# A change to a kernel

A Trainium2 kernel in raw Bass for eight cores. Each change is traced through the code before it is run; then its result is given, and at the end why.

## The inputs

From the reference program:

~~~python
kernel_name = 'mk_flamingo_gated_d1_seqx_r2_7ab65c'
~~~

The reference program's inputs, by name, type and shape, before any split over the cores:

~~~text
x: float32 [4, 1024, 512]
ctx_1024: float32 [4, 2048, 512]
mask_BxS2_ik0: int32 [4, 2048]
g_xattn: float32 [1]
g_ffn: float32 [1]
L0_xattn_Wq: float32 [512, 512]
L0_xattn_bq: float32 [512]
L0_xattn_Wk: float32 [512, 512]
L0_xattn_bk: float32 [512]
L0_xattn_Wv: float32 [512, 512]
L0_xattn_bv: float32 [512]
L0_ffn_m1: float32 [512, 64]
L0_ffn_m2: float32 [64, 32, 64]
L0_ffn_mb: float32 [32, 64]
L0_ffn_w1: float32 [512, 32, 64]
L0_ffn_w2: float32 [64, 32, 512]
L0_ffn_b2: float32 [512]
~~~

## The kernel

This version passes the check below. Parts that the changes do not touch are left out, as marked.

~~~python
from collections import namedtuple
from contextlib import ExitStack
from math import prod
import concourse.bass as bass
from concourse import mybir
F32 = mybir.dt.float32
F16 = mybir.dt.float16
I32 = mybir.dt.int32
ACT = mybir.ActivationFunctionType
ALU = mybir.AluOpType
AX_X = mybir.AxisListType.X
P = 128
B, SQ, SKV, D, H = 4, 1024, 2048, 512, 16
# ... lines 14 to 19 left out
DFF = D1 * D2
# ... lines 21 to 23 left out
N = 512
BANKS = 8
HG = P // W
GROUPS = H // HG
CC = SKV // N
JT = SKV // P
ST = N // P
# ... lines 31 to 33 left out
ITEMS = HG * ST * CC
assert N * CORES == B * SQ
# ... lines 36 to 43 left out
for _g in range(2, GROUPS):
    _next = [item for c in range(CC) for item in chunk_items(_g, c)]
    LATER += _next[:LEAD] + [("turn", _g - 1)] + _next[LEAD:]
LATER += [("turn", GROUPS - 1)]
# ... lines 48 to 58 left out
AT_W = {"k": 24576, "v": 32768, "q": 40960}
AT_SPILL, AT_PAIR_H, AT_PAIR_L = 49152, 57344, 65536
AT_OUT_H, AT_MASK, AT_ONES = 73728, 86016, 90112
AT_PROBS = {(0, 0): AT_STAGE[1], (0, 1): AT_W["k"], (1, 0): AT_W["v"], (1, 1): AT_PAIR_H}
AT_SUMS = (AT_PAIR_L, AT_OUT_H)
def norm_statistics(dve, n, moments, stats, small, step):
# ... lines 65 to 69 left out
    dve.tensor_tensor(gap, stats[:, :, 1], stats[:, :, 4], ALU.subtract)
    dve.tensor_tensor(tmp, stats[:, :, 2], stats[:, :, 5], ALU.add).then_inc(step, 1)
    dve.wait_ge(step, base + 2)
    dve.tensor_scalar(mean, total, 0.5, None, ALU.mult)
    dve.tensor_tensor(inv, gap, gap, ALU.mult)
    dve.tensor_scalar(rstd, tmp, 1.0 / D, EPS, ALU.mult, ALU.add).then_inc(step, 1)
    dve.wait_ge(step, base + 3)
    dve.scalar_tensor_tensor(var_eps, inv, 0.25, rstd, ALU.mult, ALU.add).then_inc(step, 1)
def norm_scale(dve, n, small, sqrt_done, step, unit=1.0):
# ... lines 79 to 83 left out
    dve.tensor_tensor(tmp, inv, inv, ALU.mult).then_inc(step, 1)
    dve.wait_ge(step, base + 6)
    dve.tensor_tensor(rstd, tmp, var_eps, ALU.mult).then_inc(step, 1)
    dve.wait_ge(step, base + 7)
    dve.tensor_scalar(tmp, rstd, -0.5 * unit, 1.5 * unit, ALU.mult, ALU.add).then_inc(step, 1)
    dve.wait_ge(step, base + 8)
    dve.tensor_tensor(rstd, inv, tmp, ALU.mult).then_inc(step, 1)
# ... lines 91 to 100 left out
def project(nc, ctx, arena, ident, banks, x, ctxT, mask, WqT, WkT, WvT, bq, bk, stacks, V, maxima, neg_max, shift, shift_loaded, w1, w2,
            w_spilled, spill_stored, g_attn, g_ffn, gate):
    K, Q = stacks
# ... lines 104 to 110 left out
    STEPS = [("K", 0, m) for m in range(GROUPS)] + [("T", 0, k) for k in range(KT)]
    STEPS += [("Q", 0, m) for m in range(GROUPS)] + [("V", 0, s) for s in range(ST)]
    for kind, c in (("K", 1), ("V", 1), ("K", 2), ("K", 3), ("V", 2), ("V", 3)):
        STEPS += [(kind, c, at) for at in range(ST)]
    assert GROUPS == ST and CC == 4
# ... lines 116 to 122 left out
    _first = number("K", 1, 1)
# ... lines 124 to 130 left out
    def sb(name, shape, dt):
        return ctx.enter_context(nc.sbuf_tensor(name, shape, dt))
    def sem(name):
        return ctx.enter_context(nc.semaphore("p_" + name))
    stage = [carve(arena, AT_STAGE[i], (KT, N), F32) for i in range(STAGES)]
    w_pair = {n: carve(arena, AT_W[n], (2, KT, D), F16) for n in "kvq"}
    w_h, w_l = ({n: w_pair[n][:, i] for n in "kvq"} for i in range(2))
    pair_h = carve(arena, AT_PAIR_H, (2, KT, N), F16)
    pair_l = carve(arena, AT_PAIR_L, (2, KT, N), F16)
    out_h = carve(arena, AT_OUT_H, (3, GROUPS, N), F16)
    out_l = V[:, 3 * ST:, :].rearrange("p j d -> p (j d)").bitcast(F16).rearrange("p (i g n) -> p i g n", i=2, g=GROUPS)
# ... lines 142 to 146 left out
    ones_h = carve(arena, AT_ONES, (N,), F16)[0:H * CC]
# ... lines 148 to 182 left out
    ROW_DMAS = 2 + GROUPS
# ... lines 184 to 209 left out
    def sync(sp):
        srcs = {"k": WkT, "v": WvT, "q": WqT}
        def load(name, halves=range(2)):
            n = load_of[name]
            for half in halves:
# ... lines 215 to 217 left out
                elif name[0] == "c":
                    c = int(name[1])
                    src = ctxT[half * HALF * P:(half + 1) * HALF * P, c * N:(c + 1) * N].rearrange(
# ... lines 221 to 224 left out
        def store(out, kind, c):
            sp.wait_ge(lo_done, LOS[number(kind, c, GROUPS - 1)] + 1)
            hi, lo = out_h[:, hi_buffer(kind, c)], out_l[:, lo_buffer(kind, c)[0]]
            low_at, high_at = (LO, (HI0, HI1)) if kind == "K" else (HI1, (HI0, LO))
            def rows(at, src, stored):
                for h in range(HG):
                    to = out[at:at + W, h, c] if kind == "K" else out[at:at + W, :, h, :]
# ... lines 232 to 246 left out
        for n, g in enumerate((g_attn, g_ffn)):
            sp.dma_start(gate[:, 0, n:n + 1], g.partition_broadcast(P)).then_inc(gates_loaded, 16)
        sp.wait_ge(bank_filled, number("T", 0, KT - 1) + 1)
        load("c1")
        store(K, "K", 0)
# ... lines 252 to 257 left out
        sp.dma_start(K[ONE_ROW:ONE_ROW + 1].rearrange("o h c g t -> o (h c g t)"), ones_h[:]).then_inc(rows_stored, 16)
        sp.dma_start(Q[MASK_ROW:MASK_ROW + 1].rearrange("o g h t -> o (g h t)"), ones_h[0:H, :]).then_inc(rows_stored, 16)
        sp.wait_ge(spread_ready, 1)
        for g in range(GROUPS):
            sp.dma_start(K[MASK_ROW:MASK_ROW + 1, :, :, g, :], mask_b[0:HG, :]).then_inc(rows_stored, 16)
        for c in range(1, CC):
            store(K, "K", c)
        sp.wait_ge(turn_left, 1)
        sp.dma_start(Q[ONE_ROW:ONE_ROW + 1, 0].rearrange("o h t -> o (h t)"), shift[:, 0, :]).then_inc(shift_loaded, 16)
    def gpsimd(pool):
# ... lines 268 to 273 left out
        def split_lo_of(name):
            for half in range(2):
                pool.wait_ge(split_hi, hi_number(name, half) + 1)
                pool.tensor_tensor(part(split_to(name, pair_l, w_l), half), part(source(name), half),
                                   part(split_to(name, pair_h, w_h), half), ALU.subtract
# ... lines 279 to 287 left out
        def spill_split(n):
            pool.wait_ge(spill_hi, n + 1)
            to = spill_out(n)
            pool.tensor_tensor(to[:, 1], spill_place(n), to[:, 0], ALU.subtract).then_inc(spill_lo, 1)
# ... lines 292 to 307 left out
    def scalar(act):
        def split(name, halves=range(2)):
            if name == "c1":
                act.wait_ge(bank_filled, number("Q", 0, GROUPS - 1) + 1)
            elif name == "c2":
                act.wait_ge(bank_filled, number("V", 0, ST - 1) + 1)
            elif name == "c3":
                act.wait_ge(bank_filled, number("V", 1, ST - 1) + 1)
            for half in halves:
                wait_loaded(act, name, half)
                act.activation(part(split_to(name, pair_h, w_h), half), part(source(name), half), ACT.Copy
                               ).then_inc(split_hi, 1)
        def leave(n):
            kind, c, at = STEPS[n]
            bank = bank_of(n)
            if kind == "K" and c >= 2 and at == 0:
                act.wait_ge(high_stored[f"K{c - 2}"], HIGHS)
            if kind == "K" and c >= 2:
                act.wait_ge(set_filled, 2 * (sets_of(c - 2)[-1] + 1))
            act.wait_ge(bank_filled, n + 1)
            if kind == "V":
# ... lines 329 to 333 left out
                act.activation(V[:, c * ST + at, :], bank, ACT.Copy).then_inc(values_out, 1)
                return
            if kind == "K":
                ins = act.activation(out_h[:, hi_buffer(kind, c), at, :], bank, ACT.Identity, bias=bk_f[:, at:at + 1])
            elif kind == "Q":
                if at == 0:
                    act.wait_ge(bias_ready, 1)
                ins = act.activation(out_h[:, hi_buffer(kind, c), at, :], bank, ACT.Identity, bias=bq_s[:, at:at + 1])
            else:
                ins = act.activation(pair_h[:, PAIR["x"], at, :], bank, ACT.Copy)
            ins.then_inc(hi_done, 1)
        def spill_hi_of(n):
            act.wait_ge(spill_loaded[n % SPILL_RING], 16 * (n // SPILL_RING + 1))
            if n >= OUT_RING:
                act.wait_ge(spill_stored[n % OUT_RING], 16 * (n // OUT_RING))
            act.activation(spill_out(n)[:, 0], spill_place(n), ACT.Copy).then_inc(spill_hi, 1)
        act.wait_ge(ident_ready, 1)
        act.activation(warm[:], ident[:, 0:1], ACT.Sqrt)
        for half in range(2):
# ... lines 353 to 362 stand in the diff
                split("c1")
            if (kind, c, at) == ("V", 0, ST - 1):
                split("c2")
            if (kind, c, at) == ("V", 1, ST - 1):
                split("c3")
            if (kind, c, at) == ("K", 2, 0):
                act.wait_ge(gates_loaded, 16 * 2)
                act.activation(gate[:, 1, :], gate[:, 0, :], ACT.Tanh)
            if n in SPILL_STEPS:
                spill_hi_of(SPILL_STEPS.index(n))
    def vector(dve):
        def weight_lo(name, halves=range(2)):
            for half in halves:
                dve.wait_ge(split_hi, hi_number(name, half) + 1)
                dve.tensor_tensor(part(split_to(name, pair_l, w_l), half), part(source(name), half),
                                  part(split_to(name, pair_h, w_h), half), ALU.subtract).then_inc(split_lo[name], 1)
        def leave(n):
# ... lines 380 to 383 left out
            if kind in "KQ" and at == 0:
                before = lo_buffer(kind, c)[1]
                if before is not None:
                    dve.wait_ge(before, LOWS)
            dve.wait_ge(hi_done, LOS[n] + 1)
            if kind == "T":
                ins = dve.tensor_tensor(pair_l[:, PAIR["x"], at, :], bank, pair_h[:, PAIR["x"], at, :], ALU.subtract)
            else:
                bias = bk_f if kind == "K" else bq_s
                ins = dve.scalar_tensor_tensor(out_l[:, lo_buffer(kind, c)[0], at, :], bank, bias[:, at:at + 1],
                                               out_h[:, hi_buffer(kind, c), at, :], ALU.add, ALU.subtract)
            ins.then_inc(lo_done, 1)
        def maximum(i, h):
# ... lines 397 to 400 left out
            dve.tensor_tensor_reduce(out=bank, in0=bank, in1=mask_b[:, c * N:(c + 1) * N], scale=1.0, scalar=LOWEST,
# ... lines 402 to 411 left out
        def norm_rows():
# ... lines 413 to 420 left out
            for s in range(ST):
                last = dve.tensor_scalar(rows[:, s, :], rows[:, s, :], moments[:, 2, s:s + 1], small[:, 4, s:s + 1],
                                         ALU.subtract, ALU.mult)
# ... lines 424 to 429 left out
        dve.tensor_scalar(bq_s[:], bq_f[:], SCALE, None, ALU.mult).then_inc(bias_ready, 1)
        for n, (kind, c, at) in enumerate(STEPS):
            if n > 0:
                leave(n - 1)
            if (kind, at) == ("Q", 1):
                dve.wait_ge(spread_loaded, 16)
                dve.tensor_scalar(mask_b[:], mask_spread, MASKED, -MASKED, ALU.mult, ALU.add).then_inc(spread_ready, 1)
# ... lines 437 to 446 left out
    def tensor(pe):
        def weight(name, cols):
            return lambda k: (w_h[name][:, k, cols], w_l[name][:, k, cols])
        def moving(name, cols=slice(0, N)):
            return lambda k: (pair_h[:, PAIR[name], k, cols], pair_l[:, PAIR[name], k, cols])
# ... lines 452 to 456 left out
        def step(n):
            kind, c, at = STEPS[n]
            bank = bank_of(n)
            cols = slice(at * P, (at + 1) * P)
            if kind == "T":
# ... lines 462 to 464 left out
                for s in range(ST):
                    last = pe.transpose(bank[:, s * P:(s + 1) * P], source("x")[:, s, cols], ident[:])
# ... lines 467 to 471 left out
            left, right = {"K": (weight("k", cols), moving(f"c{c}")),
                           "V": (moving(f"c{c}", cols), weight("v", slice(0, D)))}[kind]
            for k in range(KT):
                if kind == "K" and at == 0 and k % HALF == 0:
# ... lines 476 to 483 left out
        def queries():
            def products(w, lo, last):
                for m in range(GROUPS):
                    n = number("Q", 0, m)
                    cols = slice(m * P, (m + 1) * P)
                    if w is w_h and not lo:
                        pe.wait_ge(lo_done, LOS[number("K", 0, m)] + 1)
                    for k in range(KT):
# ... lines 492 to 494 left out
                        ins = pe.matmul(bank_of(n), w["q"][:, k, cols], x[:, PAIR["x"], k, :],
# ... lines 496 to 503 left out
        def first_keys():
            groups = [slice(m * P, (m + 1) * P) for m in range(GROUPS)]
            def products(w, pair, half, start=False):
                for m, cols in enumerate(groups):
                    for k in range(half * HALF, (half + 1) * HALF):
                        pe.matmul(banks[:, m, :], w["k"][:, k, cols], pair[:, PAIR["c0"], k, :],
# ... lines 510 to 518 left out
            for m, cols in enumerate(groups):
                pair_product(pe, banks[:, m, :], weight("k", cols), moving("c0"), range(HALF, KT), start=False
                             ).then_inc(bank_filled, 1)
        def maxima_set(i):
            c, g, s = SETS[i]
            pe.wait_ge(hi_done, LOS[number("K", c, g)] + 1)
# ... lines 525 to 528 left out
            for h in range(HG):
# ... lines 530 to 533 left out
                rows = slice(h * W, (h + 1) * W)
                last = pe.matmul(banks[:, RING + h, :], out_h[rows, hi_buffer("Q", 0), g, s * P:(s + 1) * P],
                                 out_h[rows, hi_buffer("K", c), g, :], start=True, stop=True)
# ... lines 537 to 548 left out
    return Stage(sync, gpsimd, scalar, vector, tensor, {
        "bank_filled": bank_filled, "steps": len(STEPS), "values_out": values_out, "set_free": set_free,
        "rows_stored": rows_stored, "rows": 16 * ROW_DMAS, "high_stored": high_stored, "highs": HIGHS,
        "low_stored": low_stored, "lows": LOWS, "c3_split": split_lo["c3"]})
def attend(nc, ctx, arena, before, ident, banks, x, bv, stacks, V, maxima, neg_max, shift, shift_loaded, w_spilled, spill_stored,
           x_f, heads, den, gate, w1_h, w1_l, w2_h, w2_l, m1, m2, mb, m1_f, m1_h, m1_l, m2_f, m2_1, m2_2, m1_ready, m2_ready, bias_ready):
    K, Q = stacks
    PAIRS = JT // 2
    UNITS = GROUPS * PAIRS
    QUADS = UNITS // 2
    QUADS_OF = PAIRS // 2
    SCORES = 2 * HG
    SCORE_RING, SLOT_RING, SUM_BANK, O_BANK, DEN_BANK = 3, 2, 5, 6, 7
    SLOT_BANK = SCORE_RING
    LAST_RING = SCORE_RING + 1
    LAST_SCORE = SCORES * PAIRS * (GROUPS - 1)
    assert LAST_SCORE % SCORE_RING == 0
    SPREAD = PAIRS * (GROUPS - 1) - 1
    EVEN = len(LATER) - 1
    items_of = [list(range(EVEN * u // SPREAD, EVEN * (u + 1) // SPREAD)) if u < SPREAD else [] for u in range(UNITS)]
# ... lines 569 to 571 left out
    ZERO_AT, HI_AT = UNITS - 7, UNITS - 4
# ... lines 573 to 577 left out
    def sums_before(quad):
        return 3 * quad - (quad == QUADS)
    def pool_heads(g):
        return HG - 1 if g < GROUPS - 1 else HG // 2
    def sum_banks(g):
        return banks[:, SUM_BANK + 1 - (HG - pool_heads(g)):SUM_BANK + 1, :]
    def sb(name, shape, dt):
        return ctx.enter_context(nc.sbuf_tensor(name, shape, dt))
    def sem(name):
        return ctx.enter_context(nc.semaphore("a_" + name))
    probs = {at: carve(arena, AT_PROBS[at], (HG, N), F32) for at in AT_PROBS}
    quad_sum = [carve(arena, at, (HG, N), F32) for at in AT_SUMS]
    selector = carve(arena, AT_ONES, (GROUPS, W), F32)
# ... lines 591 to 611 left out
    exp_done = sem("exp_done")
# ... lines 613 to 616 left out
    den_done = sem("den_done")
    den_copied = sem("den_copied")
    o_copied = sem("o_copied")
# ... lines 620 to 622 left out
    def sync(sp):
# ... lines 624 to 626 left out
        def load_weight(to, part, w, groups_done):
            if groups_done > 0:
                sp.wait_ge(exp_done, SCORES * PAIRS * groups_done)
            pieces, _, _, cols = w_spilled.shape
            to = to.rearrange("p k (m f) c -> p (k m) f c", f=cols // N)
            for f in range(cols // N):
                src = w_spilled[w * pieces // 2:(w + 1) * pieces // 2, :, part, f * N:(f + 1) * N]
                sp.dma_start(to[:, :, f, :], src.rearrange("n p c -> p n c")).then_inc(w_loaded, 16)
        sp.dma_start(mb_f[:], mb.rearrange("o (p c) -> (o p) c", p=P)).then_inc(mb_loaded, 16)
        sp.wait_ge(before["rows_stored"], before["rows"])
        sp.wait_ge(before["set_free"], HG * len(SETS))
        for name in ("Q0", "K3"):
            sp.wait_ge(before["high_stored"][name], before["highs"])
# ... lines 640 to 643 left out
        for at in (0, DL):
# ... lines 645 to 651 left out
        sp.wait_ge(exp_done, SCORES * PAIRS * (GROUPS - 1))
        for at in (0, DL):
# ... lines 654 to 656 left out
        for i, at in enumerate((BIAS_HI, BIAS_LO)):
# ... lines 658 to 661 left out
    def gpsimd(pool):
        pool.wait_ge(before["bank_filled"], before["steps"])
        pool.wait_ge(before["set_free"], HG * len(SETS))
        for name in ("K2", "K3"):
            pool.wait_ge(before["high_stored"][name], before["highs"])
        for quad in range(QUADS):
            total, own = quad_sum[quad % 2], pool_heads(quad // QUADS_OF)
            if quad >= 2:
                pool.wait_ge(den_done, quad - 1)
            pool.wait_ge(exp_done, SCORES * (2 * quad + 1))
            pool.tensor_tensor(total[:, 0:own], probs[0, 0][:, 0:own], probs[0, 1][:, 0:own], ALU.add
                               ).then_inc(pool_summed, 1)
            pool.wait_ge(exp_done, SCORES * (2 * quad + 1) + HG)
            pool.wait_ge(pool_summed, 3 * quad + 1)
            pool.tensor_tensor(total[:, 0:own], total[:, 0:own], probs[1, 0][:, 0:own], ALU.add
                               ).then_inc(pool_summed, 1)
            if quad < QUADS - 1:
                pool.wait_ge(exp_done, SCORES * (2 * quad + 2))
                pool.wait_ge(pool_summed, 3 * quad + 2)
                pool.tensor_tensor(total[:, 0:own], total[:, 0:own], probs[1, 1][:, 0:own], ALU.add
                                   ).then_inc(pool_summed, 1)
            if quad == RESIDUAL_AT[0] - 1:
                pool.wait_ge(bv_loaded, 16)
                pool.tensor_scalar(bv_f[:], bv_f[:], gate[:, 1, 0:1], None, ALU.mult).then_inc(bv_scaled, 1)
            if quad in RESIDUAL_AT:
                pool.wait_ge(x_loaded, 16)
                pool.wait_ge(bv_scaled, 1)
                rows = x_f[:, RESIDUAL_AT.index(quad), :]
                pool.tensor_tensor(rows, rows, bv_f[:], ALU.add)
            if quad == M1_AT[1]:
                pool.wait_ge(m1_hi, 1)
                pool.tensor_tensor(m1_l[:], m1_f[:], m1_h[:], ALU.subtract).then_inc(m1_ready, 1)
        pool.wait_ge(exp_done, SCORES * UNITS)
        pool.wait_ge(pool_summed, 3 * QUADS - 1)
        pool.wait_ge(m2_loaded, 16 * 2)
        pool.wait_ge(m2_hi, 1)
        rows = slice(DL, 2 * DL)
# ... lines 699 to 707 stand in the diff
            for q in range(SCORES):
                jj, h = divmod(q, HG)
                if h == 0 and u >= 2:
                    act.wait_ge(pv_done, 2 * (u - 2) + jj + 1)
                    act.wait_ge(pool_summed, 3 * (quad - 1) + (2 + jj if u % 2 else 1))
                    act.wait_ge(dve_summed, 2 * (u - 2) + jj + 1)
                act.wait_ge(scores_ready, SCORES * u + q + 1)
                act.activation(probs[u % 2, jj][:, h, :], banks[:, score_bank(SCORES * u + q), :], ACT.Exp
                               ).then_inc(exp_done, 1)
            if u == PAIRS:
                for stored in spill_stored:
                    act.wait_ge(stored, 16 * w_spilled.shape[0] // len(spill_stored))
            if u % PAIRS == 0 and u > 0:
                copy_o(u // PAIRS - 1)
            if u == 0:
                act.wait_ge(mb_loaded, 16)
                act.activation(mb_h[:, 0, :], mb_f[:], ACT.Copy).then_inc(mb_hi, 1)
            if u == M1_AT[0]:
                act.wait_ge(m1_loaded, 16 * 2)
                act.activation(m1_h[:], m1_f[:], ACT.Copy).then_inc(m1_hi, 1)
# ... lines 728 to 736 stand in the diff
            bank = banks[:, SLOT_BANK + n % SLOT_RING, :]
            dve.wait_ge(slot_filled, n + 1)
            if kind == "turn":
                dve.tensor_copy(shift[:, g, :], bank[0:HG * ST, 0:P]).then_inc(slot_free, 1)
                return
            _, _, c, h, s = LATER[n]
            column = item_column(h, s, c)
            dve.tensor_reduce(maxima[:, g, column:column + 1], bank, AX_X, ALU.max).then_inc(slot_free, 1)
            if LATER[n] == chunk_items(g, CC - 1)[-1]:
                dve.wait_ge(slot_free, n + 1)
                dve.tensor_reduce(neg_max[:, 0:HG * ST], maxima[:, g, :].rearrange("p (r c) -> p r c", c=CC),
                                  AX_X, ALU.max, negate=True).then_inc(neg_max_ready, 1)
        def add(u, jj):
            g, p = divmod(u, PAIRS)
            total, terms = sum_banks(g), probs[u % 2, jj][:, pool_heads(g):HG, :]
            dve.wait_ge(exp_done, SCORES * u + HG * (jj + 1))
# ... lines 753 to 759 left out
        def copy_sum(g):
            dve.wait_ge(dve_summed, 2 * PAIRS * (g + 1) - (g == GROUPS - 1))
            if g > 0:
                dve.wait_ge(den_done, QUADS_OF * g)
            dve.tensor_copy(quad_sum[g % 2][:, pool_heads(g):HG, :], sum_banks(g)).then_inc(sum_copied, 1)
        dve.wait_ge(before["rows_stored"], before["rows"])
        dve.memset(selector[:], 0.0).then_inc(zeros_ready, 1)
        dve.wait_ge(zeros_ready, 1)
        for g in range(GROUPS):
            dve.memset(selector[:, g, g:g + 1], 1.0).then_inc(selector_ready, 1)
        for u in range(UNITS):
# ... lines 771 to 780 left out
            if u == ZERO_AT:
                dve.wait_ge(exp_done, SCORES * PAIRS * (GROUPS - 1))
                dve.memset(m2_2[0:DL, :], 0.0).then_inc(m2_zeros, 1)
                dve.wait_ge(mb_hi, 1)
                dve.tensor_tensor(mb_h[:, 1, :], mb_f[:], mb_h[:, 0, :], ALU.subtract).then_inc(mb_lo, 1)
# ... lines 786 to 788 left out
        add(UNITS - 1, 0)
        copy_sum(GROUPS - 1)
    def tensor(pe):
        def stacked(name):
            pe.wait_ge(before["high_stored"][name], before["highs"])
            pe.wait_ge(before["low_stored"][name], before["lows"])
        def slot(n):
# ... lines 796 to 799 left out
            elif n == 0:
                pe.wait_ge(before["values_out"], JT)
                pe.wait_ge(before["set_free"], HG * (len(SETS) - 1) + 1)
# ... lines 803 to 808 left out
            pe.matmul(bank, Q[0:ONE_ROW, g, h, s * P:(s + 1) * P], K[0:ONE_ROW, h, c, g, :],
                      start=True, stop=True).then_inc(slot_filled, 1)
        def scores(u, q):
            g, p = divmod(u, PAIRS)
            jj, h = divmod(q, HG)
            j, n = 2 * p + jj, SCORES * u + q
            if n == 0:
                pe.wait_ge(before["rows_stored"], before["rows"])
                stacked("Q0")
            if g == 0 and q == 0 and j % ST == 0:
                stacked(f"K{j // ST}")
            if p == 0 and q == 0:
                pe.wait_ge(shift_loaded, 16 * (g + 1))
            if n < SCORE_RING:
                pe.wait_ge(before["values_out"], JT - ST + n + 1)
            if n >= LAST_SCORE + LAST_RING:
                pe.wait_ge(exp_done, n - LAST_RING + 1)
            elif n >= LAST_SCORE + SCORE_RING:
                pe.wait_ge(slot_free, len(LATER))
            elif n >= SCORE_RING:
                pe.wait_ge(exp_done, n - SCORE_RING + 1)
            pe.matmul(banks[:, score_bank(n), :], K[0:ROWS, h, j // ST, g, j % ST * P:(j % ST + 1) * P], Q[0:ROWS, g, h, :],
                      start=True, stop=True).then_inc(scores_ready, 1)
        def values(u, jj):
            g, p = divmod(u, PAIRS)
            pe.wait_ge(exp_done, SCORES * u + HG * (jj + 1))
            if u == 0 and jj == 0:
                pe.wait_ge(before["values_out"], JT)
                pe.wait_ge(before["set_free"], HG * len(SETS))
            if p == 0 and jj == 0 and g > 0:
                pe.wait_ge(o_copied, g)
            for h in range(HG):
                last = pe.matmul(banks[h * W:(h + 1) * W, O_BANK, :], V[:, 2 * p + jj, g * P + h * W:g * P + (h + 1) * W],
                                 probs[u % 2, jj][:, h, :], start=(p == 0 and jj == 0), stop=(p == PAIRS - 1 and jj == 1))
            last.then_inc(pv_done, 1)
        def sum_keys(g, terms, heads_of, start, stop):
            for h in heads_of:
                last = pe.matmul(banks[h * W:(h + 1) * W, DEN_BANK, :], selector[:, g, :], terms[:, h, :],
                                 start=start, stop=stop)
            return last
        def denominators(quad):
            g = quad // QUADS_OF
            if quad == 0:
                pe.wait_ge(selector_ready, GROUPS)
            pe.wait_ge(pool_summed, sums_before(quad + 1))
            last = sum_keys(g, quad_sum[quad % 2], range(pool_heads(g)), quad == 0, False)
            if quad % QUADS_OF == QUADS_OF - 1:
                pe.wait_ge(sum_copied, g + 1)
                last = sum_keys(g, quad_sum[g % 2], range(pool_heads(g), HG), g == 0, False)
            last.then_inc(den_done, 1)
        for u in range(UNITS):
            todo = items_of[u]
            for q in range(SCORES):
                scores(u, q)
                if u == SPREAD and q == TURN_AT:
                    slot(EVEN)
                elif u < SPREAD:
                    for n in todo[len(todo) * q // SCORES:len(todo) * (q + 1) // SCORES]:
                        slot(n)
                if q % HG == VALUES_AT and u > 0:
                    values(u - 1, q // HG)
            if u % 2 and u > 1:
# ... lines 871 to 878 stand in the diff
def ffn(nc, ctx, arena, before, ident, banks, stacks, V, x_f, heads, den, gate, m1_h, m1_l, m2_1, m2_2, m1_ready, m2_ready, bias_ready, b2,
        w1_h, w1_l, w2_h, w2_l, out):
    QT = DFF // N
    ITEMS = ST * QT
    GB = N // D2
    RT = N // P
    AT_XT, AT_LR, PREPS = 0, 1, 2
    PREP_BANK, Y_BANK = 7, 6
    MIDS, MID_BANK, BEHIND = 4, 2, 3
    TURN_BANK = MID_BANK
    TURNS, LAST = 4, ITEMS - 1
    DEN_BANK, WARM_TURNS, SPLIT_TURNS = [0] + [5] * (ST - 1), 32, 5
    ROWS_BANK = [PREP_BANK, 1]
    STEPS = 9
    HEADS_BANK = [PREP_BANK, 4] + [PREP_BANK] * (ST - 2)
    def sb(name, shape, dt):
        return ctx.enter_context(nc.sbuf_tensor(name, shape, dt))
    def sem(name):
        return ctx.enter_context(nc.semaphore("f_" + name))
    x1 = V[:, 2 * QT:2 * QT + ST, :]
    scale = sb("scale", [P, ST * H], F32)
    xn = V[:, 2 * QT + ST:2 * QT + 2 * ST, :]
    K, Q = stacks
    xT_h, xT_l = (K[:, i, :, GROUPS - 1, :] for i in range(2, 4))
    lr_h = carve(arena, AT_PROBS[0, 0], (N,), F16)
    lr_l = carve(arena, AT_PROBS[0, 0] + 1024, (N,), F16)
    peak = sb("peak", [P, 2, GB], F32)
    goes_on = carve(arena, AT_PROBS[0, 0] + 2048, (N,), F32)
    is_peak = carve(arena, AT_PROBS[0, 1], (2, N), F32)
    count = carve(arena, AT_PROBS[0, 1] + 4096, (2, N), F32)
    act_pair = carve(arena, AT_PROBS[1, 0], (2, 2, N), F16)
    act_f = carve(arena, AT_PROBS[1, 0] + 4096, (2, N), F32)
    aT = carve(arena, AT_PROBS[1, 1], (TURNS, 2 * RT, P), F16)
    result = carve(arena, AT_SUMS[0] + 4096, (2, D), F32)
    b2_f = carve(arena, AT_SUMS[0], (D,), F32)
    b2_g = carve(arena, AT_SUMS[0] + 2048, (D,), F32)
# ... lines 915 to 918 left out
    b2_loaded = sem("b2_loaded")
    zeros_ready = sem("zeros_ready")
    eps_ready = sem("eps_ready")
    b2_ready = sem("b2_ready")
# ... lines 923 to 926 left out
    prep_free = sem("prep_free")
    den_turned = sem("den_turned")
    inverted = sem("inverted")
    x1_done = sem("x1_done")
    ln_step = sem("f_ln_step")
    sqrt_done = sem("f_sqrt_done")
    biased = sem("biased")
    logits_filled = sem("logits_filled")
    mid_filled = sem("mid_filled")
    w2_done = sem("w2_done")
    peak_done = sem("peak_done")
    is_peak_done = sem("is_peak_done")
# ... lines 939 to 944 stand in the diff
    last_high = sem("last_high")
    last_low = sem("last_low")
    result_ready = sem("result_ready")
    result_stored = [sem(f"result_stored{i}") for i in range(2)]
    def part(tensor, half):
        return tensor[:, half * HALF:(half + 1) * HALF]
    def prep_number(s, kind):
        return PREPS * s + kind + 1
    def sync(sp):
        sp.wait_ge(before["den_done"], before["sums"] - 2)
        sp.dma_start(b2_f[:], b2.partition_broadcast(P)).then_inc(b2_loaded, 16)
        def store(s):
            sp.wait_ge(result_ready, s + 1)
            sp.dma_start(out[s * P:(s + 1) * P, :], result[:, s % 2, :]).then_inc(result_stored[s % 2], 16)
        for u in range(LAST):
            sp.wait_ge(low_done, u + 1)
            if u >= TURNS:
                sp.wait_ge(w2_done, u - TURNS + 1)
            sp.dma_start_transpose(aT[:, u % TURNS], act_pair[:, u % 2].rearrange("p i n -> p (i n)")).then_inc(turned[u % TURNS], 16)
            if u % QT == QT - 2 and u >= QT:
                store(u // QT - 1)
        store(ST - 1)
# ... lines 967 to 980 stand in the diff
            act.activation(small[:, 3, s:s + 1], small[:, 2, s:s + 1], ACT.Sqrt, bias=eps[:]).then_inc(sqrt_done, 1)
        def xT_hi(s):
            act.wait_ge(prep_filled, prep_number(s, AT_XT) + 1)
            act.activation(xT_h[:, :, s * P:(s + 1) * P], banks[:, PREP_BANK, :].rearrange("p (k t) -> p k t", t=P), ACT.Copy
                           ).then_inc(prep_hi, 1)
        def first_hi():
            for half in range(2):
                act.wait_ge(prep_filled, half + 1)
                act.activation(part(xT_h, half)[:, :, 0:P], banks[:, ROWS_BANK[half], 0:HALF * P].rearrange("p (k t) -> p k t", t=P),
                               ACT.Copy).then_inc(prep_hi, 1)
        def lr_hi(s):
            act.wait_ge(prep_filled, prep_number(s, AT_LR) + 1)
            act.activation(lr_h[:, s * P:(s + 1) * P], banks[:, PREP_BANK, 0:P], ACT.Copy).then_inc(prep_hi, 1)
        def high(u):
            act.wait_ge(act_done, u + 1)
# ... lines 996 to 1001 stand in the diff
            act.activation(aT[:, LAST % TURNS, 0:RT].rearrange("p f t -> p (f t)"), banks[:, TURN_BANK, :], ACT.Relu
                           ).then_inc(last_high, 1)
        act.wait_ge(eps_ready, 1)
        root(0)
        first_hi()
        lr_hi(0)
        for u in range(ITEMS):
            s, q = divmod(u, QT)
            if u < LAST:
                high(u)
            if u == 0:
                root(1)
# ... lines 1014 to 1024 left out
    def vector(dve):
        def preset():
            dve.wait_ge(before["pv_done"], before["values"] - 3)
            dve.wait_ge(before["pool_summed"], before["pool_sums"])
# ... lines 1029 to 1033 left out
        def denominators(tiles):
            dve.wait_ge(den_turned, tiles[-1] + 1)
            cols = slice(tiles[0] * H, (tiles[-1] + 1) * H)
            dve.reciprocal(scale[:, cols], banks[:, DEN_BANK[tiles[0]], cols]).then_inc(inverted, len(tiles))
        def scaled_heads(s):
            bank = banks[:, HEADS_BANK[s], :]
            dve.wait_ge(heads_turned, s + 1)
            dve.wait_ge(inverted, s + 1)
            dve.tensor_tensor(xn[:, s, :].rearrange("p (h w) -> p h w", w=W), bank.rearrange("p (h w) -> p h w", w=W),
                              scale[:, s * H:(s + 1) * H].unsqueeze(2).to_broadcast([P, H, W]), ALU.mult).then_inc(heads_left, 1)
        def residual(s):
            dve.wait_ge(heads_left, s + 1)
            dve.scalar_tensor_tensor(x1[:, s, :], xn[:, s, :], gate[:, 1, 0:1], x_f[:, s, :], ALU.mult, ALU.add).then_inc(x1_done, 1)
            dve.wait_ge(x1_done, s + 1)
            dve.bn_stats(stats[:, s, :], x1[:, s, :]).then_inc(ln_step, 1)
        def statistics(s):
# ... lines 1050 to 1052 left out
            dve.tensor_scalar(gap, even_mean, odd_mean, 0.5, ALU.subtract, ALU.mult)
            dve.tensor_scalar(moments[:, 2, s:s + 1], even_mean, odd_mean, 0.5, ALU.add, ALU.mult)
            dve.tensor_scalar(sq, even_sq, odd_sq, 1.0 / D, ALU.add, ALU.mult).then_inc(ln_step, 1)
            dve.wait_ge(ln_step, STEPS * s + 2)
            dve.scalar_tensor_tensor(var, gap, gap, sq, ALU.mult, ALU.add).then_inc(ln_step, 1)
            dve.wait_ge(ln_step, STEPS * s + 3)
            dve.tensor_scalar(var_eps, var, EPS, None, ALU.add).then_inc(ln_step, 1)
        def norm(s):
# ... lines 1061 to 1064 left out
            dve.scalar_tensor_tensor(tmp, inv, inv, var_eps, ALU.mult, ALU.mult).then_inc(ln_step, 1)
            dve.wait_ge(ln_step, STEPS * s + 6)
            dve.tensor_scalar(tmp, tmp, -0.5, 1.5, ALU.mult, ALU.add).then_inc(ln_step, 1)
            dve.wait_ge(ln_step, STEPS * s + 7)
            dve.tensor_tensor(rstd, inv, tmp, ALU.mult).then_inc(ln_step, 1)
            dve.wait_ge(ln_step, STEPS * s + 8)
            dve.tensor_scalar(xn[:, s, :], x1[:, s, :], moments[:, 2, s:s + 1], rstd, ALU.subtract, ALU.mult).then_inc(ln_step, 1)
        def xT_lo(s):
            dve.wait_ge(prep_hi, prep_number(s, AT_XT) + 1)
            dve.tensor_tensor(xT_l[:, :, s * P:(s + 1) * P], banks[:, PREP_BANK, :].rearrange("p (k t) -> p k t", t=P),
                              xT_h[:, :, s * P:(s + 1) * P], ALU.subtract).then_inc(prep_free, 1)
        def first_lo():
            for half in range(2):
                dve.wait_ge(prep_hi, half + 1)
                dve.tensor_tensor(part(xT_l, half)[:, :, 0:P], banks[:, ROWS_BANK[half], 0:HALF * P].rearrange("p (k t) -> p k t", t=P),
                                  part(xT_h, half)[:, :, 0:P], ALU.subtract).then_inc(prep_free, 1)
        def lr_lo(s):
            dve.wait_ge(prep_hi, prep_number(s, AT_LR) + 1)
# ... lines 1083 to 1092 stand in the diff
                                     aT[:, LAST % TURNS, 0:RT].rearrange("p f t -> p (f t)"), ALU.max, ALU.subtract
                                     ).then_inc(last_low, 1)
        def finish(u):
            if u < 0 or u % QT != QT - 1:
                return
            s = u // QT
            dve.wait_ge(w2_done, u + 1)
            dve.wait_ge(biased, s + 1)
            if s >= 2:
                dve.wait_ge(result_stored[s % 2], 16 * (s // 2))
            dve.scalar_tensor_tensor(result[:, s % 2, :], banks[:, Y_BANK, :], gate[:, 1, 1:2], x1[:, s, :],
                                     ALU.mult, ALU.add).then_inc(result_ready, 1)
        def mask(u):
            par = u % 2
            logits = banks[:, par, :].rearrange("p (g d) -> p g d", d=D2)
            dve.wait_ge(logits_filled, u + 1)
            dve.tensor_reduce(peak[:, par, :], logits, AX_X, ALU.max).then_inc(peak_done, 1)
            dve.wait_ge(peak_done, u + 1)
            dve.tensor_tensor(is_peak[:, par, :].rearrange("p (g d) -> p g d", d=D2), logits,
                              peak[:, par, :].unsqueeze(2).to_broadcast([P, GB, D2]), ALU.is_equal
                              ).then_inc(is_peak_done, 1)
            dve.wait_ge(is_peak_done, u + 1)
            dve.tensor_tensor_scan(count[:, par, :], goes_on[:], is_peak[:, par, :], 0.0, ALU.mult, ALU.add
                                   ).then_inc(count_done, 1)
# ... lines 1117 to 1122 stand in the diff
        denominators(range(1))
        scaled_heads(0)
        residual(0)
        statistics(0)
        norm(0)
        denominators(range(1, ST))
        first_lo()
        scaled_heads(1)
        dve.wait_ge(zeros_ready, 3)
        lr_lo(0)
        residual(1)
        mask(0)
        for u in range(ITEMS):
            s, q = divmod(u, QT)
            activations(u)
            if u == 0:
                statistics(1)
            if u == 2:
                lr_lo(1)
# ... lines 1142 to 1155 stand in the diff
                    scaled_heads(s + 1)
                    residual(s + 1)
                    statistics(s + 1)
                if q == 1:
                    norm(s + 1)
                if q == 2:
                    xT_lo(s + 1)
        low_last()
        for u in range(ITEMS - BEHIND, ITEMS):
            finish(u)
    def tensor(pe):
        bank = banks[:, PREP_BANK, :]
        def turn_den(s):
            pe.matmul(banks[:, DEN_BANK[s], s * H:(s + 1) * H], den[:, s * P:(s + 1) * P],
                      ident[:].rearrange("p (h w) -> p w h", w=W)[:, 0:GROUPS, :], start=True, stop=True
                      ).then_inc(den_turned, 1)
        def turn_heads(s):
            if s > 1:
                pe.wait_ge(prep_free, prep_number(s, 0))
            for g in range(GROUPS):
                last = pe.transpose(banks[:, HEADS_BANK[s], g * P:(g + 1) * P], heads[:, g, s * P:(s + 1) * P], ident[:])
# ... lines 1177 to 1187 left out
        def controller(s):
            rows = slice(s * P, (s + 1) * P)
# ... lines 1190 to 1195 left out
        def logits(u):
            s, q = divmod(u, QT)
            rows, cols = slice(s * P, (s + 1) * P), slice(q * N, (q + 1) * N)
# ... lines 1199 to 1203 left out
            pe.matmul(banks[:, u % 2, :], lr_l[:, rows], m2_2[:, cols], start=False, stop=True).then_inc(logits_filled, 1)
        def first(u, tiles=range(KT)):
            s, q = divmod(u, QT)
            rows = slice(s * P, (s + 1) * P)
            if u >= MIDS and tiles[0] == 0:
                pe.wait_ge(act_done, u - MIDS + 1)
            if u == HEADS_BANK[1] - MID_BANK:
                pe.wait_ge(heads_left, 2)
            pair_product(pe, banks[:, MID_BANK + u % MIDS, :], lambda k: (xT_h[:, k, rows], xT_l[:, k, rows]),
                         lambda k: (w1_h[:, k, q, :], w1_l[:, k, q, :]), tiles, start=(tiles[0] == 0), stop=(tiles[-1] == KT - 1)
                         ).then_inc(mid_filled, 1)
        def turn_last():
            pe.wait_ge(act_done, LAST + 1)
            for a in range(RT):
                last = pe.transpose(banks[:, TURN_BANK, a * P:(a + 1) * P], act_f[:, LAST % 2, a * P:(a + 1) * P], ident[:])
            last.then_inc(last_turned, 1)
        def second(u):
            if u < 0:
                return
            s, q = divmod(u, QT)
            if u == LAST:
                pe.wait_ge(last_low, 1)
            else:
                pe.wait_ge(turned[u % TURNS], 16 * (u // TURNS + 1))
            if q == 0 and s > 0:
                pe.wait_ge(result_ready, s)
            pair_product(pe, banks[:, Y_BANK, :], lambda a: (aT[:, u % TURNS, a, :], aT[:, u % TURNS, RT + a, :]),
# ... lines 1231 to 1239 stand in the diff
        for n in range(WARM_TURNS):
            pe.transpose(banks[:, Y_BANK, 0:P], ident[:], ident[:])
        turn_rows(0)
        for n in range(SPLIT_TURNS):
            pe.transpose(banks[:, Y_BANK, 0:P], ident[:], ident[:])
        pe.wait_ge(m1_ready, 1)
        controller(0)
        pe.wait_ge(before["w_loaded"], 16 * 8)
        first(0, range(HALF))
        pe.wait_ge(m2_ready, 2)
        pe.wait_ge(bias_ready, 16 * 2)
        logits(0)
        first(0, range(HALF, KT))
        for u in range(ITEMS):
            s, q = divmod(u, QT)
# ... lines 1255 to 1271 left out
        second(LAST - 2)
        turn_last()
        second(LAST - 1)
        second(LAST)
    return Stage(sync, gpsimd, scalar, vector, tensor, {})
def build(nc, x, ctxT, mask, g_attn, g_ffn, WqT, bq, WkT, bk, WvT, bv, m1, m2, mb, w1, w2, b2, out):
    with ExitStack() as ctx:
        def sb(name, shape, dt):
            return ctx.enter_context(nc.sbuf_tensor(name, shape, dt))
        ident = sb("ident", [P, P], F32)
        banks = ctx.enter_context(nc.psum_tensor("banks", [P, BANKS, N], F32))
        shift_loaded = ctx.enter_context(nc.semaphore("shift_loaded"))
        K = sb("K_stack", [P, HG, CC, GROUPS, N], F16)
        Q = sb("Q_stack", [P, GROUPS, HG, N], F16)
        V = sb("V", [P, JT, D], F32)
        maxima = sb("maxima", [P, GROUPS, ITEMS], F32)
        neg_max = sb("neg_max", [P, P], F32)
        shift = sb("shift", [HG * ST, GROUPS, P], F16)
        w_spilled = nc.dram_tensor("w_spilled", (2 * KT * 2, P, 2, DFF // 2), F16).ap()
        spill_stored = [ctx.enter_context(nc.semaphore(f"spill_stored{i}")) for i in range(4)]
        gate = sb("gate", [P, 2, 2], F32)
        arena = sb("arena", [P, ARENA // 2], F16)
        projected = project(nc, ctx, arena, ident, banks, x, ctxT, mask, WqT, WkT, WvT, bq, bk, (K, Q), V, maxima, neg_max, shift,
                            shift_loaded, w1, w2, w_spilled, spill_stored, g_attn, g_ffn, gate)
        x_f = carve(arena, AT_SPILL, (ST, D), F32)
        heads = carve(arena, AT_W["q"], (GROUPS, N), F32)
        den = carve(arena, AT_OUT_H + 8192, (N,), F32)
# ... lines 1299 to 1303 left out
        m2_1 = K[:, 0, :, GROUPS - 1, :]
        m1_ready, m2_ready, bias_ready = (ctx.enter_context(nc.semaphore(name)) for name in ("m1_ready", "m2_ready", "bias_ready"))
        w1_l = carve(arena, AT_STAGE[0], (KT, DFF // N, N), F16)
        w1_h, w2_h, w2_l = (K[:, :, :, g, :] for g in range(3))
        attended = attend(nc, ctx, arena, projected.sems, ident, banks, x, bv, (K, Q), V, maxima, neg_max, shift, shift_loaded,
                          w_spilled, spill_stored, x_f, heads, den, gate, w1_h, w1_l, w2_h, w2_l, m1, m2, mb, m1_f, m1_h, m1_l,
                          m2_f, m2_1, m2_2, m1_ready, m2_ready, bias_ready)
        fed = ffn(nc, ctx, arena, attended.sems, ident, banks, (K, Q), V, x_f, heads, den, gate, m1_h, m1_l, m2_1, m2_2,
                  m1_ready, m2_ready, bias_ready, b2, w1_h, w1_l, w2_h, w2_l, out)
# ... lines 1313 to 1338 left out
def kernel(x, ctx_1024, mask_BxS2_ik0, g_xattn, g_ffn, L0_xattn_Wq, L0_xattn_bq, L0_xattn_Wk, L0_xattn_bk,
# ... lines 1340 to 1362 left out
    rows = a(x).reshape(CORES, N, D)
    ctxT = a(ctx_1024).transpose(0, 2, 1)
    masks = a(mask_BxS2_ik0)[:, None, :].repeat(H, axis=1).reshape(B, H * CC, N)
    per_core = []
    for core in range(CORES):
# ... lines 1368 to 1372 left out
    out = nc.dram_tensor("out_x", (N, D), _mybir.dt.float32, kind="ExternalOutput").ap()
# ... lines 1374 to 1376 left out
~~~

## The check

Each version is built for the chip and then run in the instruction-level simulator with its race detector on. The run must end, and the outputs must be finite and agree with the reference within bounds. A version can fail by a data race, a semaphore race, a deadlock, NaN or inf, wrong values, a read of memory that it has not written, or a refusal by the build. The simulator fills memory that was never written with NaN and refuses most reads of bytes that still belong to an earlier tile.

## Change 1, to the kernel above

~~~diff
--- before.py
+++ after.py
@@ -353,10 +353,11 @@
             split("k", [half])
             split("c0", [half])
         norm_root(act, 0, small, sqrt_done, ln_step)
-        split("q")
         act.wait_ge(consts_loaded, 16 * 2)
         for n, (kind, c, at) in enumerate(STEPS):
             leave(n)
+            if (kind, c) == ("K", 0) and at < 2:
+                split("q", [at])
             if (kind, at) == ("T", KT - 1):
                 split("v")
             if (kind, at) == ("Q", GROUPS - 1):
@@ -699,9 +700,13 @@
         by_n = lambda t: t[rows, :].rearrange("p (q n) -> p q n", n=N)
         pool.tensor_tensor(m2_1[rows], by_n(m2_f), by_n(m2_2), ALU.subtract).then_inc(m2_ready, 1)
     def scalar(act):
-        def copy_o(g):
+        def copy_o(g, pieces=(slice(0, N),)):
             act.wait_ge(pv_done, 2 * PAIRS * (g + 1))
-            act.activation(heads[:, g, :], banks[:, O_BANK, :], ACT.Copy).then_inc(o_copied, 1)
+            for cols in pieces:
+                act.activation(heads[:, g, cols], banks[:, O_BANK, cols], ACT.Copy).then_inc(o_copied, 1)
+        def copy_den(cols):
+            act.wait_ge(den_done, QUADS + 1)
+            act.activation(den[:, cols], banks[:, DEN_BANK, cols], ACT.Copy).then_inc(den_copied, 1)
         act.wait_ge(before["c3_split"], 2)
         for u in range(UNITS):
             quad = u // 2
@@ -728,9 +733,9 @@
         act.wait_ge(m2_loaded, 16 * 2)
         act.activation(m2_1[0:DL], m2_f[0:DL, :].rearrange("p (q n) -> p q n", n=N), ACT.Copy).then_inc(m2_ready, 1)
         act.activation(warm[:], ident[:, 0:1], ACT.Sqrt)
-        copy_o(GROUPS - 1)
-        act.wait_ge(den_done, QUADS + 1)
-        act.activation(den[:], banks[:, DEN_BANK, :], ACT.Copy).then_inc(den_copied, 1)
+        copy_den(slice(0, P))
+        copy_o(GROUPS - 1, (slice(0, P), slice(P, N)))
+        copy_den(slice(P, N))
     def vector(dve):
         def slot(n):
             kind, g = LATER[n][:2]
@@ -871,8 +876,9 @@
                 denominators(u // 2 - 1)
         values(UNITS - 1, 0)
         denominators(QUADS - 1)
+        pe.wait_ge(exp_done, SCORES * UNITS)
+        sum_keys(GROUPS - 1, probs[1, 1], range(HG), False, True).then_inc(den_done, 1)
         values(UNITS - 1, 1)
-        sum_keys(GROUPS - 1, probs[1, 1], range(HG), False, True).then_inc(den_done, 1)
     return Stage(sync, gpsimd, scalar, vector, tensor, {
         "den_done": den_done, "sums": QUADS + 1, "den_copied": den_copied, "o_copied": o_copied, "w_loaded": w_loaded,
         "pv_done": pv_done, "values": 2 * UNITS, "pool_summed": pool_summed, "pool_sums": 3 * QUADS - 1, "sum_copied": sum_copied})
@@ -939,6 +945,7 @@
     count_done = sem("count_done")
     act_done = sem("act_done")
     high_done = sem("high_done")
+    relu_done = sem("relu_done")
     low_done = sem("low_done")
     turned = [sem(f"turned{i}") for i in range(TURNS)]
     last_turned = sem("last_turned")
@@ -967,14 +974,28 @@
         for k in range(2):
             sp.wait_ge(result_stored[k], 16 * ST // 2)
     def gpsimd(pool):
-        pool.wait_ge(m2_ready, 2)
-        pool.wait_ge(b2_loaded, 16)
-        pool.tensor_scalar(b2_g[:], b2_f[:], gate[:, 1, 1:2], None, ALU.mult).then_inc(b2_ready, 1)
-        pool.wait_ge(b2_ready, 1)
-        for s in range(ST):
+        def low(u):
+            pool.wait_ge(relu_done, u + 1)
+            if u > 0:
+                pool.wait_ge(low_done, u)
+            pool.tensor_tensor(act_pair[:, u % 2, 1], act_f[:, u % 2, :], act_pair[:, u % 2, 0], ALU.subtract).then_inc(low_done, 1)
+        def bias(s, lows):
+            pool.wait_ge(low_done, lows)
             pool.wait_ge(w2_done, QT * s + 1)
             pool.wait_ge(ln_step, STEPS * (s + 1))
             pool.tensor_tensor(x1[:, s, :], x1[:, s, :], b2_g[:], ALU.add).then_inc(biased, 1)
+            pool.wait_ge(biased, s + 1)
+        pool.wait_ge(m2_ready, 2)
+        for u in range(LAST):
+            low(u)
+            if u == 0:
+                pool.wait_ge(low_done, 1)
+                pool.wait_ge(b2_loaded, 16)
+                pool.tensor_scalar(b2_g[:], b2_f[:], gate[:, 1, 1:2], None, ALU.mult).then_inc(b2_ready, 1)
+                pool.wait_ge(b2_ready, 1)
+            if u > 0 and u % QT == 0:
+                bias(u // QT - 1, u + 1)
+        bias(ST - 1, LAST)
     def scalar(act):
         def root(s):
             act.wait_ge(ln_step, STEPS * s + 3)
@@ -996,6 +1017,8 @@
             if u >= 2:
                 act.wait_ge(turned[(u - 2) % TURNS], 16 * ((u - 2) // TURNS + 1))
             act.activation(act_pair[:, u % 2, 0], act_f[:, u % 2, :], ACT.Relu).then_inc(high_done, 1)
+            act.wait_ge(high_done, u + 1)
+            act.activation(act_f[:, u % 2, :], act_f[:, u % 2, :], ACT.Relu).then_inc(relu_done, 1)
         def high_last():
             act.wait_ge(last_turned, 1)
             act.wait_ge(w2_done, LAST - TURNS + 1)
@@ -1083,10 +1106,6 @@
             rows = slice(DL, 2 * DL)
             dve.tensor_tensor(lr_l[rows, s * P:(s + 1) * P], banks[rows, PREP_BANK, 0:P], lr_h[rows, s * P:(s + 1) * P],
                               ALU.subtract).then_inc(prep_free, 1)
-        def low(u):
-            dve.wait_ge(high_done, u + 1)
-            dve.scalar_tensor_tensor(act_pair[:, u % 2, 1], act_f[:, u % 2, :], 0.0, act_pair[:, u % 2, 0],
-                                     ALU.max, ALU.subtract).then_inc(low_done, 1)
         def low_last():
             dve.wait_ge(last_high, 1)
             dve.scalar_tensor_tensor(aT[:, LAST % TURNS, RT:].rearrange("p f t -> p (f t)"), banks[:, TURN_BANK, :], 0.0,
@@ -1117,6 +1136,8 @@
         def activations(u):
             dve.wait_ge(mid_filled, u + 2)
             dve.wait_ge(count_done, u + 1)
+            if u >= 2:
+                dve.wait_ge(low_done, u - 1)
             dve.scalar_tensor_tensor(act_f[:, u % 2, :], count[:, u % 2, :], 1.0, banks[:, MID_BANK + u % MIDS, :],
                                      ALU.is_equal, ALU.mult).then_inc(act_done, 1)
         preset()
@@ -1142,14 +1163,11 @@
             if q == 3 and 0 < s < ST - 1:
                 lr_lo(s + 1)
             if u == 0:
-                low(u)
                 norm(1)
             if u + 1 < ITEMS:
                 mask(u + 1)
             if u == 0:
                 xT_lo(1)
-            if 0 < u < LAST:
-                low(u)
             finish(u - BEHIND)
             if 0 < s < ST - 1:
                 if q == 0:
@@ -1231,9 +1249,11 @@
                          lambda a: (w2_h[:, q, a, :], w2_l[:, q, a, :]), range(RT),
                          start=(q == 0), stop=(q == QT - 1)).then_inc(w2_done, 1)
         pe.wait_ge(before["den_copied"], 1)
+        turn_den(0)
         pe.wait_ge(before["o_copied"], GROUPS)
-        turn_den(0)
         turn_heads(0)
+        pe.wait_ge(before["o_copied"], GROUPS + 1)
+        pe.wait_ge(before["den_copied"], 2)
         for s in range(1, ST):
             turn_den(s)
         turn_heads(1)
~~~

### Trace

**Step 1. Inventory.**
- Project scalar: `split("q")` moves from before the STEPS loop to `split("q", [at])` after `leave(0)` and `leave(1)`; touches `split_hi`.
- Attend scalar: `copy_o` gains pieces, `copy_den` is new. The order becomes den[0:P], heads[3] 0:P, heads[3] P:N, den[P:N]. Banks 6 and 7, semaphores `o_copied` and `den_copied`.
- Attend tensor: the last `sum_keys` moves ahead of `values(UNITS-1, 1)` behind an `exp_done` wait.
- Ffn: new `relu_done`; `low` moves from Vector to GpSimd, with an in-place Relu of `act_f` on Scalar.
- Ffn gpsimd: `bias(s, lows)` is interleaved with `low`.
- Ffn vector: `low` and its calls are removed; `activations` gets a `low_done` wait.
- Ffn tensor: `turn_den(0)` and `turn_heads(0)` start on smaller counts; the waits for 5 and 2 follow.

**Step 2. Could the moved q split renumber `split_hi`?** Scalar still emits k and c0 halves, then q0, q1, then v after the T steps, so the order is unchanged. Does `leave(0)` or `leave(1)` need q? They wait on `bank_filled` 1 and 2 from `first_keys`, which uses only `weight("k")` and `c0`. K has GROUPS = 4 steps at c = 0, so at = 0 and 1 both occur. The placement of `split_lo_of("q")` is in left-out lines. The printed lines show no cycle.

**Step 3. Final sum move.** UNITS = 4·8 = 32, QUADS = 16, SCORES = 8. `pe.wait_ge(exp_done, SCORES * UNITS)` waits 256, the number of exps. `probs[1, 1]` belongs to unit 31, jj = 1, and is complete by then. `den_done` gets 16 from the quads and then 17. Scalar's `copy_den` waits 17, so bank 7 is final at the first copy. Scalar's exps have no dependency on `den_done` 17, so this ordering cannot deadlock.

**Step 4. Counts of the copies.** `o_copied`: groups 0 to 2 give 3, the first piece of group 3 gives 4, the second gives 5. `values` waits at most 3. `den_copied` becomes 1 after columns 0:128 and 2 after columns 128:512. The waits `GROUPS + 1` and 2 match the totals.

**Step 5. What PE reads at the early point.** `turn_den(0)` reads `den[:, 0:P]`, covered by `den_copied` ≥ 1. It writes bank 0 columns 0:16; Scalar is past all its exps there. `turn_heads(0)` reads `heads[:, g, 0:P]`, g = 0 to 3; the fourth is covered by `o_copied` ≥ 4. The reads are sound.

**Step 6. What PE writes there.** Is the target of `turn_heads(0)` free? `HEADS_BANK = [PREP_BANK, 4] + ...`, with `PREP_BANK, Y_BANK = 7, 6`, so g = 0 to 3 write bank 7 columns 0:512. In attend, `SUM_BANK, O_BANK, DEN_BANK = 5, 6, 7`: bank 7 holds the denominators. Scalar's queue is:
 - `copy_den(slice(0, P))`: reads bank 7, 0:128, `den_copied` = 1
 - heads[3], 0:128 from bank 6: `o_copied` = 4
 - heads[3], 128:512 from bank 6: `o_copied` = 5
 - `copy_den(slice(P, N))`: reads bank 7, 128:512, `den_copied` = 2

PE's printed sequence is `wait_ge(den_copied, 1)`, `turn_den(0)`, `wait_ge(o_copied, GROUPS)`, `turn_heads(0)`. Inside `turn_heads`, the `prep_free` wait is guarded by `s > 1`, so s = 0 has none. The wait `pe.wait_ge(before["den_copied"], 2)` stands only after `turn_heads(0)`.

At `o_copied` = 4 PE may therefore transpose into bank 7 columns 128:512 while Scalar still owes the read of those same columns. Scalar's own wait in `copy_den` is `den_done` 17, already met, and says nothing about the later PE writes. No semaphore orders the two accesses in either direction.

**Step 7. Could timing or a page rule rescue it?** Scalar has a 384-column copy and then another 384-column copy to do after `o_copied` 4. PE needs only four 128-column transposes. The overlap or overwrite is thus the normal schedule. The Trainium skill's PSUM page adds that a TensorE write and a ScalarE read on one bank and quadrant at once is a collision, whatever the columns; both cover all 128 partitions here. In the old code `den_copied` 1 stood for the whole bank, so that WAR was closed. It is now open.

**Step 8. Bank 6.** The second piece of `copy_o` reads bank 6 until `o_copied` 5. The first new PE writers of bank 6 are the `WARM_TURNS` transposes, after `wait_ge(o_copied, GROUPS + 1)`. That closes it.

**Step 9. Ffn low path.** u = 0: Scalar writes `act_pair` high, waits `high_done` 1, rewrites `act_f[0]`, `relu_done` 1; GpSimd subtracts, `low_done` 1. u = 2: `activations(2)` waits `low_done` 1, so `act_f[0]` is free. u = 15: `low_done` 14 covers low(13), the last user of `act_f[1]`. GpSimd's write of `act_pair[u % 2, 1]` follows the old transpose through Scalar's `turned` wait and `relu_done`. Both operands are SBUF, so GpSimd may take them. relu(f) − high equals max(f, 0) − high, the former value.

**Step 10. Bias and deadlock.** `bias(0)` runs after low(4): `w2_done` 1, `ln_step` 9. `finish(3)` runs at u = 6 and needs `biased` 1, which needs low(4), `w2_done` 1 and `ln_step` 9. `bias(1)` follows low(8), ahead of `finish(7)` at u = 10. `bias(3)` waits `low_done` 15 and `w2_done` 13, before `finish(15)`. No cycle appears.

**Step 11. Weighing.** The fault found is the unordered pair on bank 7: PE's `turn_heads(0)` against Scalar's `copy_den(slice(P, N))`. It follows from printed waits alone and holds on every schedule. Overwritten denominators would also give wrong values, but the race detector should meet the pair first. The forecast is a data race at the start of the ffn stage.

Verdict before the run: it fails with a data race (chance of passing: 4 in 100).

### Result

The version failed with a data race.

~~~text
PsumBankConflict: PSUM bank conflict (core 0): PE WRITE(banks) and the earlier Activation READ(banks) both use PSUM bank 7, partitions 0-31, and nothing orders them: the earlier instruction is Activation instruction #340 and engine PE is only synchronized with Activation instructions through #338.
Prior Instruction I-1493 : ACT Activation wait:S[a_den_done]>=17 out=[dt.float32@arena_set+20608:[[22784, 128], [1, 384]]] in=[dt.float32@banks_set+3712:[[4096, 128], [1, 384]], 0, 1, 0] func=ActivationFunctionType.Copy  update:S[a_den_copied]++1
Current Instruction I-4620 :  PE Matmult wait:S[a_o_copied]>=4 out=[dt.float32@banks_set+3584:[[4096, 128], [1, 128]]] in=[dt.float32@ident_set:[[128, 128], [1, 128]], dt.float32@arena_set+10240:[[22784, 128], [1, 128]]] start_tensor_calc=True stop_tensor_calc=True is_transpose=True tile_size=(128, 128) tile_position=(0, 0) 
~~~

## Trying a fix

Step 6 found it: I-4620 is a `turn_heads(0)` transpose released by `a_den_done`'s successor wait, `a_o_copied` >= 4; I-1493, Activation #340, is `copy_den(slice(P, N))`. PE must see `den_copied` 2 first, and Scalar should reach that count before copying group 3's heads.

~~~diff
--- before.py
+++ after.py
@@ -735,6 +735,6 @@
         act.activation(warm[:], ident[:, 0:1], ACT.Sqrt)
         copy_den(slice(0, P))
+        copy_den(slice(P, N))
         copy_o(GROUPS - 1, (slice(0, P), slice(P, N)))
-        copy_den(slice(P, N))
     def vector(dve):
         def slot(n):
@@ -1251,8 +1251,8 @@
         pe.wait_ge(before["den_copied"], 1)
         turn_den(0)
+        pe.wait_ge(before["den_copied"], 2)
         pe.wait_ge(before["o_copied"], GROUPS)
         turn_heads(0)
         pe.wait_ge(before["o_copied"], GROUPS + 1)
-        pe.wait_ge(before["den_copied"], 2)
         for s in range(1, ST):
             turn_den(s)
~~~

Both reads of bank 7 now finish before `turn_heads(0)` writes it, and the second heads piece still reads bank 6 only, guarded by `o_copied` 5. The totals stay 2 and 5. `copy_den` needs only `den_done` 17, which PE signals before its last `values`, so no cycle arises. The remaining risk is a fault that this one hid, in the GpSimd low path or in left-out lines around the q split; none is visible in the printed waits. Chance of passing: 85 in 100.

The patched version passed the check.

The run confirms that the order on bank 7 is restored, and the patched version was not run on a chip. The patch cures the fault. It gives up the copy order of change 1, so `turn_heads(0)` no longer overlaps `copy_den(slice(P, N))`. By the printed queue either hunk alone would order the pair; no run tested one alone. "`a_den_done`'s successor wait" is wrong: `a_den_done` belongs to I-1493 on Scalar, while I-4620 waits on `a_o_copied`.

## Why change 1 failed

Unordered PSUM accesses of two engines conflict by bank and quadrant, not by column, so the reported columns, 0:128 written and 128:512 read, conflict although they are disjoint. The message names the bank and the partitions as what both use, and the Trainium skill's PSUM page states the rule. Before the change one `den_copied` count stood for the whole bank, and PE awaited it before `turn_heads(0)`. A chip could be harmed too: the page gives wrong data and an error status for colliding reads, and overwritten denominators are wrong without a collision.

The trace in hindsight. The forecast was right. Step 6 decided it, and step 7 supplied the bank rule under which disjoint columns still conflict; the reported write is the g = 0 transpose. Step 2 left `split_lo_of("q")` to unprinted lines, and the end of `turn_heads`, after its transposes, is also left out. The patched version keeps the q split, the GpSimd `low` and the interleaved `bias`, so the check accepts those parts, traced in steps 2, 9 and 10; a simulator pass settles nothing about the chip.

To carry over. When one PSUM evacuation is split into column pieces with a semaphore count each, find the next writer of that bank and quadrant on another engine and require its wait to cover the last piece, because between two engines the conflict goes by bank and quadrant and a count for the first columns frees nothing for that writer.
